# A change to a kernel

A Trainium2 kernel in raw Bass. Each change is traced through the code before it is run; then its result is given, and at the end why.

## The inputs

From the reference program:

~~~python
kernel_name = 'mk_conv_attn_hybrid_d2_conv_nchw512_r4_289ad9'
~~~

The reference program's inputs, by name, type and shape:

~~~text
x: float32 [16, 128, 16, 16]
L0_conv_Wq: float32 [16, 128]
L0_conv_bq: float32 [16]
L0_conv_Wk: float32 [16, 128]
L0_conv_bk: float32 [16]
L0_conv_Wv: float32 [128, 128]
L0_conv_bv: float32 [128]
L0_conv_gamma: float32 [1]
L1_attn_Wq: float32 [128, 128]
L1_attn_Wk: float32 [128, 128]
L1_attn_Wv: float32 [128, 128]
L1_attn_Wo: float32 [128, 128]
L1_ffn_router_w: float32 [128, 8]
L1_ffn_router_b: float32 [8]
L1_ffn_w1: float32 [8, 128, 256]
L1_ffn_b1: float32 [8, 256]
L1_ffn_wg: float32 [8, 256, 256]
L1_ffn_bg: float32 [8, 256]
L1_ffn_wv: float32 [8, 256, 256]
L1_ffn_bv: float32 [8, 256]
L1_ffn_w2: float32 [8, 256, 128]
L1_ffn_b2: float32 [8, 128]
~~~

## The kernel

This version passes the check below. Parts that the changes do not touch are left out, as marked.

~~~python
from contextlib import ExitStack
import concourse.bass as bass
import numpy as np
from concourse import mybir
F32 = mybir.dt.float32
F32R = mybir.dt.float32r
BF16 = mybir.dt.bfloat16
U32 = mybir.dt.uint32
I32 = mybir.dt.int32
ALU = mybir.AluOpType
ACT = mybir.ActivationFunctionType
AX = mybir.AxisListType
B = 16
C = 128
N = 256
P = 128
TPB = N // P
NT = B * TPB
TOK = B * N
KD = 16
H = 8
HD = 16
E = 8
TOP = 2
FF = 256
# ... lines 26 to 30 left out
QROWS = STACK + 3
# ... lines 32 to 34 left out
ROW = C + 2
PAIR = 2 * P
SLOTS = TOK + PAIR
MAXT = TOK // PAIR
# ... lines 39 to 45 stand in the diff
PADS = E + SPARE
FIRST_COLS = (("gavg", P), ("ident", P), ("wkv", C + KD), ("wq", KD), ("bkv", C + KD), ("bq", 1), ("gamma", 1))
LATER_COLS = (("lower", P), ("awq", C), ("awk", C), ("awv", C), ("awo", 2 * C), ("rw", E), ("rb", E),
              ("target", 2 * NT), ("prefer", E), ("first_slot", E), ("step", MAXT), ("upto", E * E),
              ("tile_no", ST), ("powers", 8))
N_FIRST = sum(n for _, n in FIRST_COLS)
N_COLS = N_FIRST + sum(n for _, n in LATER_COLS)
def need(eng, sem, items, per=1, cap=None):
    v = items * per
    if isinstance(v, int):
        if cap is not None:
            v = min(v, cap * per)
        if v <= 0:
            return
    eng.wait_ge(sem, v)
def done(eng, sem, images, per=1, extra=0):
    v = images * per + extra
    if isinstance(v, int):
        v = min(v, B * per)
        if v <= 0:
            return
    eng.wait_ge(sem, v)
def waits_after(eng, met, waits, most=None):
# ... lines 69 to 93 left out
def at_step(t, at):
    return isinstance(t, int) and t == at
def within(j):
    return not isinstance(j, int) or 0 <= j < ST
def pick(t, i, n=1):
    return t[:, bass.ds(i, n), :].rearrange("p a n -> p (a n)")
def steps(eng, step, last):
    for t in range(FIRST):
        step(t, t % 2)
    with eng.Fori(FIRST, LAST - 1, 2) as i:
        for u in range(2):
# ... lines 105 to 114 stand in the diff
    pad.view(np.uint32)[:, :, C + 1] = TOP * TOK + np.arange(PADS * PAIR).reshape(PADS, PAIR)
    tok = NT * row[:, None, None] + np.arange(NT)[None, None, :] + TOK * np.arange(TOP)[None, :, None]
# ... lines 117 to 126 left out
def hybrid_block(nc, x, cols, w1_t, b1, wg, bg, wv, bv2, w2, b2, pad, out):
    ctx = ExitStack()
    with ctx:
        def sb(name, shape, dt=F32):
            return ctx.enter_context(nc.sbuf_tensor(name, shape, dt))
# ... lines 132 to 135 left out
        X = sb("X", [P, B, N])
        T = sb("T", [P, NT, C])
        A = sb("A", [P, E, 2 * FF])
        bias = sb("bias", [P, E, 4])
        w2s = sb("w2s", [P, E, FF // P, C])
        b2s = sb("b2s", [P, E, C])
# ... lines 142 to 144 left out
        ones = sb("ones", [P, P], BF16)
# ... lines 146 to 156 left out
        kvT = [sb(f"kvT{p}", [P, TPB, C + KD]) for p in range(2)]
# ... lines 158 to 175 left out
        oT = [sb(f"oT{p}", [P, 16, 32]) for p in range(2)]
        rden = [sb(f"rden{p}", [P, 16]) for p in range(2)]
        onrm = [sb(f"onrm{p}", [P, 16, 32]) for p in range(2)]
# ... lines 179 to 197 left out
        mask = [sb(f"mask{p}", [P, TPB, E], BF16) for p in range(2)]
        cum = [sb(f"cum{p}", [P, TPB, E], BF16) for p in range(2)]
# ... lines 200 to 203 left out
        bgvr = sb("bgvr", [4 * E, P])
# ... lines 205 to 224 stand in the diff
        prob = sb("prob", [P, H, TPB, N])
        MX = [ps(f"MX{i}", [P, 2, N]) for i in range(2)]
        EX = [ps(f"EX{i}", [P, 2, N]) for i in range(2)]
        PV = ps("PV", [P, 2, N])
        W = [ps(f"W{i}", [P, 512]) for i in range(3)]
        scr = nc.dram_tensor("qk_parts", (B, 6, P, N), BF16, kind="Internal").ap()
        slots = nc.dram_tensor("slots", (E * SLOTS + SPARE * PAIR, ROW), F32, kind="Internal").ap()
        res = nc.dram_tensor("res", (TOP * TOK + PADS * PAIR, C), F32, kind="Internal").ap()
        rows2 = [r[:, 0, :, 0:C] for r in rows]
        at, col = 0, {}
# ... lines 235 to 237 left out
        gavg, ident, wkv, wq, bkv_b = (col[k] for k in ("gavg", "ident", "wkv", "wq", "bkv"))
# ... lines 239 to 244 left out
        slot_step = col["step"]
        upto_c = col["upto"]
        tile_no = col["tile_no"]
        powers = col["powers"]
# ... lines 249 to 257 stand in the diff
        sg = [halves(t) for t in rest]
        gT = [sb(f"gT{p}", [P, FF // P, PAIR]) for p in range(2)]
        yb = [sb(f"yb{p}", [P, 2, C]) for p in range(2)]
# ... lines 261 to 275 stand in the diff
            g_eps g_rstd g_shift idb_ok xn_ok xs_ok kv_mm kv_ok q_mm q_ok vk_mm vk_ok out_mm x1_ok
            t1_mm T_ok bn1 agg1 nm1_ok ve1_ok rs1_ok nb1_ok tn1_ok t2_mm xnT_ok qk_mm hi_ok rest_ok
            mid_ok lo_ok v_mm v_ok vaug_ok parts_st stack_ld mx_mm mx_ok mp0 mr0 mp1 mp2 mT_mm mT_ok
# ... lines 279 to 285 stand in the diff
        s = {n: sem(n) for n in names}
        def pad_slots(eng, experts, pad_ok):
            eng.wait_ge(s["cnt_ok"], 1)
            for e in experts:
                n_e = eng.value_load(cnt_i[0:1, e:e + 1], min_val=0, max_val=TOK)
                eng.dma_start(slots[bass.ds(n_e + e * SLOTS, PAIR), :], pad[e]).then_inc(s[pad_ok], 16)
# ... lines 292 to 296 left out
        def _(sp):
# ... lines 298 to 316 left out
            def step(t, p):
# ... lines 318 to 345 left out
                                 parts[q][:]).then_inc(s["parts_st"], 16)
# ... lines 347 to 366 stand in the diff
                sp.wait_ge(s[f"res_st{lane}"], 32 * len(range(lane, ST, 4)))
            sp.wait_ge(s["xs_ok"], B)
            sp.wait_ge(s["pv_mm"], 2 * B)
# ... lines 370 to 381 left out
        def _(pool):
# ... lines 383 to 398 left out
            def scatter_rows(b, q, n):
                done_after(pool, met, (s["route"], b + 1, ROUTE), (s["copy_ok"], b + 1),
                           (s["tag_ok"], b + 1), (s["gate_ok"], b + 1))
                for k in range(TPB):
# ... lines 403 to 408 stand in the diff
                if live(b):
# ... lines 410 to 441 left out
                    root(b, q, nm1, ve1, rs1, nb1, "nm1_ok", "ve1_ok", "rs1_ok", "nb1_ok", "tn1_ok")
# ... lines 443 to 448 stand in the diff
                pool.tensor_tensor(rs[q][:], ve[q][:], neg_half[:, 0:TPB], ALU.pow).then_inc(s[rs_ok], 1)
                done(pool, s[nm_ok], b + 1)
# ... lines 451 to 462 stand in the diff
            act.dma_start(cs[:, N_FIRST:], cols[:, N_FIRST:]).then_inc(s["c_ld"], 16)
            def head_exp(b, h):
                done(act, s["ex_mm"], b, H, h + 1)
                done(act, s["pv_mm"], b - 1, 2, h // 4 + 1)
                act.activation(prob[:, h, :, :], EX[h % 2][:], ACT.Exp, scale=SCALE).then_inc(s["ex_ok"], 1)
# ... lines 468 to 473 left out
            def norm_plus_x(b, p):
                done(act, s["x1_ok"], b - 1)
                act.activation(xs[p][:], pick(X, b), ACT.Identity, scale=grstd1[:, bass.ds(b, 1)],
                               bias=gshift[:, bass.ds(b, 1)]).then_inc(s["xs_ok"], 1)
            def layer_norm(b, q, rs, nb, tn, nb_ok, tn_ok, used):
                done_after(act, (s["c_ld"], 16), (s[nb_ok], b + 1), (s[used], b - 1))
# ... lines 480 to 485 stand in the diff
# ... lines 486 to 498 left out
                if live(b):
                    done(act, s["vk_mm"], b + 1)
                    done(act, s["out_mm"], b - 1)
                    act.activation(vkz[q][0:KD, :], W[1][0:KD, 0:C], ACT.Copy,
# ... lines 503 to 508 stand in the diff
                b, q = t - 1, o
                if live(b):
                    done(act, s["qk_mm"], b + 1)
                    done(act, s["parts_st"], b - 1, 16)
                    act.copy(part(parts[q], 0), halves(W[0])).then_inc(s["hi_ok"], 1)
# ... lines 514 to 535 left out
                if live(b):
                    done(act, s["v_mm"], b + 1)
                    done(act, s["vaug_ok"], b - RING + 1)
                    act.copy(pick(vring, b % RING), W[2][:, 0:N]).then_inc(s["v_ok"], 1)
                b, q = t - 6, p
                if live(b):
                    done(act, s["route"], b, ROUTE, 1)
# ... lines 543 to 548 stand in the diff
                b, q = t, p
                if live(b):
                    done(act, s["t1_mm"], b + 1)
                    act.copy(pick(T, TPB * b, TPB), W[2][:, 0:N]).then_inc(s["T_ok"], 1)
# ... lines 553 to 569 left out
                if live(b):
# ... lines 571 to 610 stand in the diff
        @block.vector
        def _(dve):
# ... lines 613 to 641 left out
            def group_scales(lo, hi, again):
# ... lines 643 to 646 left out
                dve.tensor_scalar(grstd1[:, v], grstd[:, v], 1.0, None, ALU.add).then_inc(s["g_shift"], 1)
# ... lines 648 to 651 left out
# ... lines 652 to 657 stand in the diff
                return v.broadcast_to([P, v.shape[1], n])
            def along(v, k):
                return v.rearrange("p (o n) -> p o n", o=1).broadcast_to([P, k, v.shape[1]])
# ... lines 661 to 710 left out
            def send_to_slots(b, q):
# ... lines 712 to 715 left out
                for c in range(2):
                    dve.tensor_tensor(pickd[q][:, c], onehot[q][:, c], slot[q][:], ALU.mult).then_inc(s["route"], 1)
                rows_sent(dve, b - 2, q)
                done(dve, s["route"], b, ROUTE, ROUTE - 1)
                with nc.allow_low_precision(reason="slots are whole numbers, summed in float32"):
# ... lines 721 to 726 stand in the diff
                done(dve, s["mx_mm"], b, H, c + 1)
                if c == 0:
                    done(dve, s["mp2"], b - 1)
                dve.tensor_reduce(mneg[p][:, 2 * pair:2 * pair + 2, k], MX[c % 2][:], AX.X, ALU.max,
                                  negate=True).then_inc(s["mx_ok"], 1)
            def stats(b, q, st, ag, ve, nm, ready, bn, agg, ve_ok, nm_ok, used, route):
# ... lines 733 to 742 left out
                dve.tensor_scalar(nm[q][:], ag[q][:, :, 0], -1.0, None, ALU.mult).then_inc(s[nm_ok], 1)
            def step(t, p):
                o = 1 - p
                m = live(t - 3)
                def row_maxima(*cs):
# ... lines 748 to 753 stand in the diff
# ... lines 754 to 759 left out
                if live(b):
                    done(dve, s["pv_mm"], b + 1, 2)
                    done(dve, s["onrm_ok"], b - 1)
                    dve.transpose(oT[q][:].rearrange("p a r -> p (a r)"),
                                  PV[:].rearrange("p a n -> p (a n)")).then_inc(s["oT_ok"], 1)
                    done(dve, s["oT_ok"], b + 1)
# ... lines 766 to 771 stand in the diff
                    done(dve, s["onrm_ok"], b + 1)
# ... lines 773 to 778 stand in the diff
# ... lines 779 to 792 left out
                def maximum(c):
                    next(route, None)
# ... lines 795 to 800 stand in the diff
# ... lines 801 to 803 left out
                    dve.tensor_tensor(x1[q][:], W[1][:, 0:N], xs[q][:], ALU.add).then_inc(s["x1_ok"], 1)
# ... lines 805 to 822 left out
                if at_step(t, 1):
# ... lines 824 to 831 stand in the diff
                    dve.wait_ge(s["bgvT_ok"], 1)
                if folds(t):
# ... lines 834 to 895 stand in the diff
                v = slice(g * (NT // 8), (g + 1) * (NT // 8))
                dve.tensor_tensor(y0[:, v, :], y0[:, v, :], y1[:, v, :], ALU.add).then_inc(s["sum"], 1)
        @block.tensor
        def _(pe):
# ... lines 900 to 933 left out
            def weigh(b, q, g):
# ... lines 935 to 938 left out
                for k in range(TPB):
                    for j in range(4):
                        mm = pe.matmul(PV[32 * j:32 * j + 32, g, :], vaug[q][:, k, 4 * g + j, :],
                                       prob[:, 4 * g + j, k, :], start=(k == 0), stop=(k == TPB - 1))
# ... lines 943 to 948 stand in the diff
# ... lines 949 to 973 left out
                if live(b):
# ... lines 975 to 977 left out
                    pe.matmul(W[2][:, 0:TPB * E], tri[:], mask[q][:].rearrange("p k e -> p (k e)"),
# ... lines 979 to 984 stand in the diff
# ... lines 985 to 1001 left out
                if live(b):
# ... lines 1003 to 1005 left out
                    done(pe, s["route"], t - 7, ROUTE, ROUTE - 3)
# ... lines 1007 to 1012 stand in the diff
                    pe.matmul(W[0][:, 0:N], awq, xnT[q][:], start=True, stop=True)
                    pe.matmul(W[0][:, N:2 * N], awk, xnT[q][:], start=True, stop=True).then_inc(s["qk_mm"], 1)
# ... lines 1015 to 1021 left out
                if live(b):
# ... lines 1023 to 1026 left out
                    for k in range(TPB):
# ... lines 1028 to 1033 stand in the diff
                    done(pe, s["q_ok"], t + 1)
# ... lines 1035 to 1042 left out
                if live(b):
# ... lines 1044 to 1046 left out
                    pe.matmul(W[1][:, 0:N], vkz[q][:], qz[q][:], start=True, stop=True).then_inc(s["out_mm"], 1)
                exps(1)
# ... lines 1049 to 1054 stand in the diff
                    for k in range(TPB):
# ... lines 1056 to 1083 left out
                if folds(t):
                    done(pe, s["t2_ok"], t - 4)
                    done(pe, s["rest_ok"], t)
                    for n in range(4):
                        for k in range(FF // P):
# ... lines 1089 to 1137 stand in the diff
                for k in range(4):
# ... lines 1139 to 1177 left out
~~~

## The check

Each version is built for the chip and then run in the instruction-level simulator with its race detector on. The run must end, and the outputs must be finite and agree with the reference within bounds. A version can fail by a data race, a semaphore race, a deadlock, NaN or inf, wrong values, a read of memory that it has not written, or a refusal by the build. The simulator fills memory that was never written with NaN and refuses most reads of bytes that still belong to an earlier tile.

## Change 1, to the kernel above

~~~diff
--- before.py
+++ after.py
@@ -39,7 +39,14 @@
 ST = 39
 assert ST >= (TOP * TOK + E * (PAIR - 1)) // PAIR
 LANES = 12
-WORDS = -(-ST // 8)
+EARLY = 16
+SEEN = 12
+assert EARLY <= -(-(TOP * SEEN * N - E * (PAIR - 1)) // PAIR) and EARLY % 8 == 0
+LATE = ST - EARLY
+EARLY_WORDS = EARLY // 8
+WORDS = -(-LATE // 8)
+TAB_STEP = SEEN + 7
+RES_STEP = {0: 20, 1: 20, 2: 21, 3: 21, 4: 21, 5: 21, 6: 21}
 ROUTE = 22
 GN_FIRST = 4
 SPARE = ST - TOP * TOK // PAIR
@@ -105,10 +112,17 @@
             step(i + u, u)
     for t in range(LAST, last):
         step(t, t % 2)
-def expert_words(eng, packed):
-    return [eng.value_load(packed[0:1, g:g + 1], min_val=0, max_val=E ** 8 - 1) for g in range(WORDS)]
+def expert_words(eng, packed, n):
+    return [eng.value_load(packed[0:1, g:g + 1], min_val=0, max_val=E ** 8 - 1) for g in range(n)]
 def expert_of(eng, words, j):
-    return eng.snap((words[j // 8] // E ** (j % 8)) % E)
+    g = j // 8 if j < EARLY else EARLY_WORDS + (j - EARLY) // 8
+    return eng.snap((words[g] // E ** (j % 8)) % E)
+def tile_banks(MX, EX, PV, W, j):
+    early = j < EARLY
+    gate = EX[j % 2][:]
+    val = MX[1][:] if early or j % 2 == 1 else W[0][:].rearrange("p (a n) -> p a n", a=2)
+    y = PV[:].rearrange("p a n -> p (a n)") if early else W[1 + j % 2][:]
+    return gate, val, y[:, 0:2 * C].rearrange("p (k c) -> p k c", c=C)
 def constants():
     row = np.arange(P)
     pad = np.zeros((PADS, PAIR, ROW), np.float32)
@@ -205,20 +219,41 @@
         bgvT = sb("bgvT", [P, 4 * E])
         w1s = sb("w1s", [P, FF // P, C])
         wgv = sb("wgv", [P, FF // P, 2 * FF])
+        e_cend = sb("e_cend", [P, E], BF16)
+        e_cnt = sb("e_cnt", [P, E])
+        e_cmp = sb("e_cmp", [P, E, MAXT])
+        e_full = sb("e_full", [P, E])
+        e_upto = sb("e_upto", [P, E, E])
+        e_ends = sb("e_ends", [P, E])
+        e_past = sb("e_past", [P, EARLY, E])
+        e_pastn = sb("e_pastn", [P, EARLY, E])
+        e_te = sb("e_te", [P, EARLY])
+        e_tstart = sb("e_tstart", [P, EARLY])
+        e_toff = sb("e_toff", [P, EARLY])
+        e_toff2 = sb("e_toff2", [P, EARLY])
+        e_te8 = sb("e_te8", [P, EARLY_WORDS, 8])
+        e_packed = sb("e_packed", [P, EARLY_WORDS], I32)
+        e_table = sb("e_table", [P, EARLY], I32)
+        e_start = sb("e_start", [P, E])
+        e_upper = sb("e_upper", [P, E])
+        taken = sb("taken", [P, E + 1])
+        step_of = sb("step_of", [P, E])
+        left = sb("left", [P, E])
+        shift = sb("shift", [P, E])
         cend = sb("cend", [P, E], BF16)
         cnt = sb("cnt", [P, E])
         cnt_i = sb("cnt_i", [P, E], I32)
         tiles_e = sb("tiles_e", [P, E])
         upto = sb("upto", [P, E, E])
         ends = sb("ends", [P, E])
-        te = sb("te", [P, ST])
-        tstart = sb("tstart", [P, ST])
-        toff = sb("toff", [P, ST])
-        toff2 = sb("toff2", [P, ST])
+        te = sb("te", [P, LATE])
+        tstart = sb("tstart", [P, LATE])
+        toff = sb("toff", [P, LATE])
+        toff2 = sb("toff2", [P, LATE])
         te1 = sb("te1", [P, WORDS * 8])
         te8 = sb("te8", [P, WORDS, 8])
         packed = sb("packed", [P, WORDS], I32)
-        table_b = sb("table_b", [P, ST], I32)
+        table_b = sb("table_b", [P, LATE], I32)
         qst = sb("qst", [P, RING, H * N], BF16)
         kst = sb("kst", [P, RING, H * N], BF16)
         vring = sb("vring", [P, RING, TPB * C])
@@ -249,9 +284,9 @@
         bgv = bgvT[:].rearrange("p (n e k) -> p e n k", n=2, e=E)
         def pair_of_rows(t, flat):
             return t[:].rearrange(flat)[:, 0:2 * ROW].rearrange("p (k c) -> p k c", c=ROW)
-        xt = ([pair_of_rows(t, "p k n -> p (k n)") for t in kvT] + [pair_of_rows(t, "p a r -> p (a r)") for t in oT]
-              + [pair_of_rows(t, "p a r -> p (a r)") for t in onrm]
-              + [sb(f"xt{p}", [P, 2, ROW])[:] for p in range(LANES - 6)])
+        xt = ([sb(f"xt{p}", [P, 2, ROW])[:] for p in range(LANES - 6)]
+              + [pair_of_rows(t, "p k n -> p (k n)") for t in kvT] + [pair_of_rows(t, "p a r -> p (a r)") for t in oT]
+              + [pair_of_rows(t, "p a r -> p (a r)") for t in onrm])
         target = [t[:, :, C + 1:C + 2].bitcast(U32) for t in xt]
         xT = [sb(f"xT{p}", [P, PAIR]) for p in range(2)]
         Ae = [sb(f"Ae{p}", [P, 2 * FF]) for p in range(2)]
@@ -261,15 +296,14 @@
         ys = [sb(f"ys{p}", [P, 2, C]) for p in range(4)]
         y0 = X[:].rearrange("p b n -> p (b n)").rearrange("p (t c) -> p t c", c=C)
         spare = prob[:].rearrange("p h k n -> p (h k n)")
-        past = spare[:, 0:ST * E].rearrange("p (j e) -> p j e", e=E)
-        pastn = spare[:, ST * E:2 * ST * E].rearrange("p (j e) -> p j e", e=E)
+        past = spare[:, 0:LATE * E].rearrange("p (j e) -> p j e", e=E)
+        pastn = spare[:, ST * E:ST * E + LATE * E].rearrange("p (j e) -> p j e", e=E)
         cmp_ = spare[:, 2 * ST * E:2 * ST * E + E * MAXT].rearrange("p (e j) -> p e j", e=E)
         y1 = prob[:].rearrange("p h k n -> p (h k n)").rearrange("p (t c) -> p t c", c=C)
         banks = [t[:].rearrange("p a n -> p (a n)") for t in (*MX, *EX)] + [
             PV[:].rearrange("p a n -> p (a n)"), W[0][:], W[1][:], W[2][:]]
-        gate_b = [t[:] for t in EX]
-        val_b = [PV[:], W[0][:].rearrange("p (a n) -> p a n", a=2)]
-        y_b = [W[1 + p][:, 0:2 * C].rearrange("p (k c) -> p k c", c=C) for p in range(2)]
+        def tile_psum(j):
+            return tile_banks(MX, EX, PV, W, j)
         fin = [t[:].rearrange("p r n -> p (r n)").bitcast(F32)[:, 0:B // 2 * N].rearrange("p (b n) -> p b n", n=N)
                for t in (qst, kst)]
         names = """x_ld0 x_ld1 x_ld2 x_ld3 f_ld c_ld z_pool z_dve g_bn g_ag g_sq g_m2 g_mm g_all g_sqm g_var
@@ -279,7 +313,7 @@
             mrow_ld ex_mm ex_ok pv_mm oT_ok rden_ok onrm_ok ao_ok wo_mm t2_ok bn2 agg2 nm2_ok ve2_ok
             rs2_ok nb2_ok tn2_ok t3_mm x2T_ok rt_mm lg_ok z_cum ones_ok w_ld fold_ld bgv_ld bgvT_mm bgvT_ok
             fold_mm A_ok fbias_mm bias_ok route lexp_ok rank_mm copy_ok tag_ok gate_ok
-            row_st0 row_st1 cend_ok cnt_mm cnt_ok tab tab_ok pad_st pad2_st slot_ld0 slot_ld1
+            row_st0 row_st1 e_cend_ok e_cnt_mm e_cnt_ok e_tab e_tab_ok taken_ok cend_ok cnt_mm cnt_ok tab tab_ok pad_st slot_ld0 slot_ld1
             slot_ld2 slot_ld3 slot_ld4 slot_ld5 slot_ld6 slot_ld7 slot_ld8 slot_ld9 slot_ld10 slot_ld11 xT_mm xT_ok Ae_ok gate_mm val_mm sg_ok gT_ok
             y_mm yb_ok ys_ok b2_ld res_st0 res_st1 res_st2 res_st3 sum fin_mm fin_ok out_st
             y_ld0 y_ld1 y_ld2 y_ld3""".split()
@@ -347,20 +381,26 @@
                 if folds(t) and folds(t + 1):
                     load_expert(t + 1)
             steps(sp, step, B + 5)
-            pad_slots(sp, range(E // 2), "pad_st")
+            sp.wait_ge(s["e_tab_ok"], 2)
             sp.wait_ge(s["vk_mm"], B)
-            sp.wait_ge(s["pad_st"], 16 * (E // 2 + 1))
-            sp.wait_ge(s["pad2_st"], 16 * (E // 2))
             for p in range(2):
-                sp.wait_ge(s[f"row_st{p}"], 16 * 4 * B // 2)
-            sp.wait_ge(s["tab_ok"], 2)
-            sp.wait_ge(s["onrm_ok"], B)
-            sp.wait_ge(s["ao_ok"], B)
+                sp.wait_ge(s[f"row_st{p}"], 16 * 4 * SEEN // 2)
             for j in range(ST):
+                if j == 8:
+                    sp.wait_ge(s["onrm_ok"], B)
+                    sp.wait_ge(s["ao_ok"], B)
+                if j == LANES:
+                    pad_slots(sp, range(E), "pad_st")
+                if j == EARLY:
+                    sp.wait_ge(s["pad_st"], 16 * (E + 1))
+                    for p in range(2):
+                        sp.wait_ge(s[f"row_st{p}"], 16 * 4 * B // 2)
+                    sp.wait_ge(s["tab_ok"], 2)
                 if j >= LANES:
                     i = j - LANES
                     sp.wait_ge(s[f"res_st{i % 4}"], 32 * (i // 4 + 1))
-                first = sp.value_load(table_b[0:1, j:j + 1], min_val=0, max_val=E * SLOTS + (SPARE - 1) * PAIR)
+                at = e_table[0:1, j:j + 1] if j < EARLY else table_b[0:1, j - EARLY:j - EARLY + 1]
+                first = sp.value_load(at, min_val=0, max_val=E * SLOTS + (SPARE - 1) * PAIR)
                 sp.dma_start(xt[j % LANES], slots[bass.ds(first, PAIR), :].rearrange("(p k) c -> p k c", k=2)
                              ).then_inc(s[f"slot_ld{j % LANES}"], 16)
             for lane in range(4):
@@ -403,6 +443,12 @@
                     pool.indirect_dma_start(
                         out=slots, out_offset=bass.IndirectOffsetOnAxis(ap=dest[q][:, n, k:k + 1], axis=0),
                         in_=rows[q][:, n, k, :], in_offset=None).then_inc(s[f"row_st{q}"], 16)
+            def res_rows(j):
+                for k in range(2):
+                    pool.wait_ge(s["ys_ok"], 2 * j + k + 1)
+                    pool.indirect_dma_start(
+                        out=res, out_offset=bass.IndirectOffsetOnAxis(ap=target[j % LANES][:, k, :], axis=0),
+                        in_=ys[j % 4][:, k, :], in_offset=None).then_inc(s[f"res_st{j % 4}"], 16)
             def step(t, p):
                 o = 1 - p
                 b, q = t - 5, o
@@ -443,6 +489,9 @@
                 b, q = t - 5, o
                 if live(b):
                     root(b, q, nm2, ve2, rs2, nb2, "nm2_ok", "ve2_ok", "rs2_ok", "nb2_ok", "tn2_ok")
+                for j in range(ST):
+                    if at_step(t, RES_STEP.get(j)):
+                        res_rows(j)
             def root(b, q, nm, ve, rs, nb, nm_ok, ve_ok, rs_ok, nb_ok, used):
                 done(pool, s[used], b - 1, TPB)
                 done(pool, s[ve_ok], b + 1)
@@ -451,12 +500,8 @@
                 done(pool, s[rs_ok], b + 1)
                 pool.tensor_tensor(nb[q][:], nm[q][:], rs[q][:], ALU.mult).then_inc(s[nb_ok], 1)
             steps(pool, step, B + 7)
-            for j in range(ST):
-                for k in range(2):
-                    pool.wait_ge(s["ys_ok"], 2 * j + k + 1)
-                    pool.indirect_dma_start(
-                        out=res, out_offset=bass.IndirectOffsetOnAxis(ap=target[j % LANES][:, k, :], axis=0),
-                        in_=ys[j % 4][:, k, :], in_offset=None).then_inc(s[f"res_st{j % 4}"], 16)
+            for j in range(len(RES_STEP), ST):
+                res_rows(j)
         @block.scalar
         def _(act):
             act.dma_start(cs[:, 0:N_FIRST], cols[:, 0:N_FIRST]).then_inc(s["f_ld"], 16)
@@ -480,6 +525,40 @@
                 for k in range(TPB):
                     act.activation(tn[:, k, :], pick(T, TPB * b + k), ACT.Identity, scale=rs[q][:, k:k + 1],
                                    bias=nb[q][:, k:k + 1]).then_inc(s[tn_ok], 1)
+            words = []
+            def tile_inputs(i):
+                if within(i):
+                    act.wait_ge(s["xT_mm"], i + 1)
+                    need(act, s["val_mm"], i - 1)
+                    act.copy(xT[i % 2][:], MX[0][:, 0, :]).then_inc(s["xT_ok"], 1)
+            def tile_gates(j):
+                if within(j):
+                    q = j % 2
+                    e = expert_of(act, words, j)
+                    need(act, s["gT_ok"], j - 1, 2)
+                    act.wait_ge(s["gate_mm"], j + 1)
+                    for k in range(2):
+                        act.activation(sg[q][:, k, :], tile_psum(j)[0][:, k, :], ACT.Silu,
+                                       bias=bias[:, bass.ds(e, 1), k:k + 1].rearrange("p o n -> p (o n)")
+                                       ).then_inc(s["sg_ok"], 1)
+            def tile_rows(i):
+                if within(i):
+                    if i >= 4:
+                        act.wait_ge(s[f"res_st{i % 4}"], 32 * (i // 4))
+                    act.wait_ge(s["yb_ok"], i + 1)
+                    for k in range(2):
+                        act.activation(ys[i % 4][:, k, :], yb[i % 2][:, k, :], ACT.Copy,
+                                       scale=xt[i % LANES][:, k, C:C + 1]).then_inc(s["ys_ok"], 1)
+            def tile(j):
+                if j not in (EARLY - 2, EARLY - 1):
+                    tile_inputs(j + 2)
+                tile_gates(j)
+                tile_rows(j - 1)
+                if j == EARLY - 2:
+                    act.wait_ge(s["tab_ok"], 2)
+                    words.extend(expert_words(act, packed, WORDS))
+                if j in (EARLY - 2, EARLY - 1):
+                    tile_inputs(j + 2)
             def step(t, p):
                 o = 1 - p
                 e = live(t - 4)
@@ -503,6 +582,8 @@
                                    scale=gamma_c).then_inc(s["vk_ok"], 1)
                 b, q = t - 6, p
                 if live(b):
+                    if at_step(t, 21):
+                        tile(3)
                     done(act, s["t3_mm"], b + 1)
                     done(act, s["rt_mm"], b - 1)
                     act.copy(x2T[q][:], W[2][:, 0:N]).then_inc(s["x2T_ok"], 1)
@@ -543,6 +624,14 @@
                     for k in range(TPB):
                         act.activation(lexp[q][:, k, :], lg[q][:, k, :], ACT.Exp,
                                        bias=lneg[q][:, k, :]).then_inc(s["lexp_ok"], 1)
+                if at_step(t, 20):
+                    act.wait_ge(s["e_tab_ok"], 2)
+                    words.extend(expert_words(act, e_packed, EARLY_WORDS))
+                    for j in range(3):
+                        tile(j)
+                if at_step(t, 21):
+                    for j in range(4, 9):
+                        tile(j)
                 if e:
                     for h in range(3):
                         head_exp(t - 4, h)
@@ -571,40 +660,19 @@
                     done(act, s["mT_mm"], b + 1)
                     done(act, s["mrow_ld"], b - 1, 48)
                     act.copy(mrow[q][:], W[2][0:3 * H * TPB, 0:P // 2].bitcast(BF16)).then_inc(s["mT_ok"], 1)
+                if at_step(t, 19):
+                    act.wait_ge(s["lo_ok"], B)
+                    act.wait_ge(s["bias_ok"], E)
+                    tile(-2)
+                    tile(-1)
             act.wait_ge(s["f_ld"], 16)
             act.wait_ge(s["c_ld"], 16)
             act.wait_ge(s["g_shift"], 2)
             norm_x(0, 0)
             norm_plus_x(0, 0)
             steps(act, step, B + 6)
-            pad_slots(act, range(E // 2, E), "pad2_st")
-            act.wait_ge(s["tab_ok"], 2)
-            words = expert_words(act, packed)
-            act.wait_ge(s["lo_ok"], B)
-            act.wait_ge(s["bias_ok"], E)
-            for j in range(-2, ST + 1):
-                i, q = j + 2, j % 2
-                if within(i):
-                    need(act, s["xT_mm"], i + 1)
-                    need(act, s["val_mm"], i - 1)
-                    act.copy(xT[q][:], MX[q][:, 0, :]).then_inc(s["xT_ok"], 1)
-                i, q = j, j % 2
-                if within(i):
-                    e = expert_of(act, words, i)
-                    need(act, s["gT_ok"], i - 1, 2)
-                    act.wait_ge(s["gate_mm"], i + 1)
-                    for k in range(2):
-                        act.activation(sg[q][:, k, :], gate_b[q][:, k, :], ACT.Silu,
-                                       bias=bias[:, bass.ds(e, 1), k:k + 1].rearrange("p o n -> p (o n)")
-                                       ).then_inc(s["sg_ok"], 1)
-                i, q = j - 1, (j - 1) % 2
-                if within(i):
-                    if i >= 4:
-                        act.wait_ge(s[f"res_st{i % 4}"], 32 * (i // 4))
-                    act.wait_ge(s["yb_ok"], i + 1)
-                    for k in range(2):
-                        act.activation(ys[i % 4][:, k, :], yb[q][:, k, :], ACT.Copy,
-                                       scale=xt[i % LANES][:, k, C:C + 1]).then_inc(s["ys_ok"], 1)
+            for j in range(9, ST + 1):
+                tile(j)
             for n, bank in enumerate(banks):
                 act.wait_ge(s["fin_mm"], n + 1)
                 act.copy(pick(fin[n // 4], 2 * (n % 4), 2), bank).then_inc(s["fin_ok"], 1)
@@ -652,6 +720,7 @@
             dve.tensor_copy(idb[:], ident).then_inc(s["idb_ok"], 1)
             group_scales(0, GN_FIRST, 0)
             dve.wait_ge(s["c_ld"], 16)
+            dve.wait_ge(s["b2_ld"], 16)
             dve.tensor_copy(tri[:], col["lower"]).then_inc(s["idb_ok"], 1)
             dve.wait_ge(s["z_cum"], 2)
             def over(v, n):
@@ -721,6 +790,69 @@
                     dve.tensor_reduce(dest[q][:].rearrange("p c k -> p (c k)"),
                                       pickd[q][:].rearrange("p c k e -> p (c k) e"), AX.X,
                                       ALU.add).then_inc(s["route"], 1)
+            words = []
+            def tile_weights(i):
+                if within(i):
+                    need(dve, s["val_mm"], i - 1)
+                    dve.tensor_copy(Ae[i % 2][:], pick(A, expert_of(dve, words, i))).then_inc(s["Ae_ok"], 1)
+            def tile_products(j):
+                if within(j):
+                    q = j % 2
+                    e = expert_of(dve, words, j)
+                    need(dve, s["y_mm"], j - 1)
+                    dve.wait_ge(s["val_mm"], j + 1)
+                    for k in range(2):
+                        dve.wait_ge(s["sg_ok"], 2 * j + k + 1)
+                        dve.scalar_tensor_tensor(gT[q][:, k, :], tile_psum(j)[1][:, k, :],
+                                                 bias[:, bass.ds(e, 1), 2 + k:3 + k].rearrange("p o n -> p (o n)"),
+                                                 sg[q][:, k, :], ALU.add, ALU.mult).then_inc(s["gT_ok"], 1)
+            def tile_rows(i):
+                if within(i):
+                    e = expert_of(dve, words, i)
+                    need(dve, s["ys_ok"], i - 1, 2)
+                    dve.wait_ge(s["y_mm"], i + 1)
+                    dve.tensor_tensor(yb[i % 2][:], tile_psum(i)[2], b2s[:, bass.ds(e, 1), :].broadcast_to([P, 2, C]),
+                                      ALU.add).then_inc(s["yb_ok"], 1)
+            def tile(j):
+                if j not in (EARLY - 2, EARLY - 1):
+                    tile_weights(j + 2)
+                tile_products(j)
+                tile_rows(j - 1)
+                if j == EARLY - 2:
+                    words.extend(expert_words(dve, packed, WORDS))
+                if j in (EARLY - 2, EARLY - 1):
+                    tile_weights(j + 2)
+            def table_of_full_tiles():
+                n_tab = [0]
+                def tab(ins):
+                    n_tab[0] += 1
+                    ins.then_inc(s["e_tab"], 1)
+                    dve.wait_ge(s["e_tab"], n_tab[0])
+                tab(dve.tensor_reduce(e_full[:], e_cmp[:], AX.X, ALU.add))
+                tab(dve.tensor_tensor(e_upto[:], along(e_full[:], E), upto_c.rearrange("p (a b) -> p a b", a=E),
+                                      ALU.mult))
+                tab(dve.tensor_reduce(e_ends[:], e_upto[:], AX.X, ALU.add))
+                tab(dve.tensor_tensor(e_past[:], tile_no[:, 0:EARLY].rearrange("p (j o) -> p j o", o=1)
+                                      .broadcast_to([P, EARLY, E]), along(e_ends[:], EARLY), ALU.is_ge))
+                tab(dve.tensor_reduce(e_te[:], e_past[:], AX.X, ALU.add))
+                tab(dve.tensor_tensor(e_pastn[:], e_past[:], along(e_full[:], EARLY), ALU.mult))
+                tab(dve.tensor_reduce(e_tstart[:], e_pastn[:], AX.X, ALU.add))
+                tab(dve.tensor_tensor(e_toff[:], tile_no[:, 0:EARLY], e_tstart[:], ALU.subtract))
+                tab(dve.tensor_scalar(e_toff2[:], e_toff[:], float(PAIR), None, ALU.mult))
+                dve.scalar_tensor_tensor(e_table[:], e_te[:], float(SLOTS), e_toff2[:], ALU.mult,
+                                         ALU.add).then_inc(s["e_tab_ok"], 1)
+                tab(dve.tensor_tensor(e_te8[:], e_te[:].rearrange("p (g u) -> p g u", u=8), along(powers, EARLY_WORDS),
+                                      ALU.mult))
+                with nc.allow_low_precision(reason="whole numbers below 2 ** 24, summed in float32"):
+                    dve.tensor_reduce(e_packed[:], e_te8[:], AX.X, ALU.add).then_inc(s["e_tab_ok"], 1)
+                tab(dve.tensor_tensor(e_start[:], e_ends[:], e_full[:], ALU.subtract))
+                tab(dve.tensor_scalar(e_upper[:], e_ends[:], float(EARLY), None, ALU.min))
+                tab(dve.memset(taken[:, E:E + 1], 0.0))
+                tab(dve.scalar_tensor_tensor(taken[:, 0:E], e_start[:], float(EARLY), e_upper[:], ALU.min,
+                                             ALU.subtract))
+                dve.tensor_tensor(step_of[:], taken[:, 0:E], taken[:, 1:E + 1], ALU.subtract).then_inc(s["taken_ok"], 1)
+                dve.wait_ge(s["e_tab_ok"], 2)
+                words.extend(expert_words(dve, e_packed, EARLY_WORDS))
             met = (s["x_ld0"], 16)
             def row_max(b, p, c):
                 k, pair = c // 4, c % 4
@@ -748,6 +880,9 @@
                     if m:
                         for c in cs:
                             row_max(t - 3, o, c)
+                if at_step(t, SEEN + 6):
+                    dve.tensor_tensor(e_cend[:], cum[(SEEN - 1) % 2][:, 1], mask[(SEEN - 1) % 2][:, 1],
+                                      ALU.add).then_inc(s["e_cend_ok"], 1)
                 row_maxima(0)
                 b, q = t, p
                 if live(b):
@@ -766,6 +901,8 @@
                     dve.reciprocal(rden[q][:], oT[q][:, :, HD]).then_inc(s["rden_ok"], 1)
                 if live(t - 7):
                     send_to_slots(t - 7, o)
+                if at_step(t, 21):
+                    tile(3)
                 row_maxima(1, 2)
                 b, q = t - 5, o
                 if live(b):
@@ -773,6 +910,15 @@
                     done(dve, s["wo_mm"], b - 1)
                     dve.transpose(ao[q][:].rearrange("p a n -> p (a n)"),
                                   onrm[q][:].rearrange("p a r -> p (a r)")).then_inc(s["ao_ok"], 1)
+                if at_step(t, SEEN + 6):
+                    dve.wait_ge(s["e_cnt_mm"], 1)
+                    dve.tensor_scalar(e_cnt[:], W[0][:, 0:E], 1.0 - PAIR, None, ALU.add).then_inc(s["e_cnt_ok"], 1)
+                    dve.wait_ge(s["e_cnt_ok"], 1)
+                    dve.tensor_tensor(e_cmp[:], e_cnt[:].rearrange("p (e o) -> p e o", o=1).broadcast_to([P, E, MAXT]),
+                                      along(slot_step, E), ALU.is_gt).then_inc(s["e_cnt_ok"], 1)
+                if at_step(t, SEEN + 7):
+                    dve.wait_ge(s["e_cnt_ok"], 2)
+                    table_of_full_tiles()
                 if at_step(t, 2):
                     group_variance(GN_FIRST, B, 1)
                 b, q = t - 1, o
@@ -795,6 +941,13 @@
                     row_maxima(c)
                     next(route, None)
                 next(route, None)
+                if at_step(t, 20):
+                    tile(0)
+                if at_step(t, 21):
+                    for j in range(4, 9):
+                        tile(j)
+                        for _ in range(5):
+                            next(route, None)
                 row_maxima(3, 4)
                 b, q = t, p
                 if live(b):
@@ -824,8 +977,16 @@
                     channel_moments(GN_FIRST, B, 1)
                 if at_step(t, 2):
                     group_scales(GN_FIRST, B, 1)
+                if at_step(t, 20):
+                    tile(1)
+                    for _ in range(5):
+                        next(route, None)
+                    tile(2)
                 for _ in route:
                     pass
+                if at_step(t, 19):
+                    tile(-2)
+                    tile(-1)
                 if at_step(t, 0):
                     dve.wait_ge(s["bgvT_mm"], 1)
                     dve.tensor_copy(bgvT[:], MX[1][:, 0, 0:4 * E]).then_inc(s["bgvT_ok"], 1)
@@ -834,62 +995,48 @@
                     need(dve, s["fbias_mm"], t + 1)
                     dve.tensor_tensor(bias[:, t, :].rearrange("p (n k) -> p n k", n=2),
                                       W[0][:, 0:4].rearrange("p (n k) -> p n k", n=2), bgv[:, t], ALU.add).then_inc(s["bias_ok"], 1)
+                if at_step(t, 21):
+                    dve.tensor_tensor(cend[:], cum[1][:, 1], mask[1][:, 1], ALU.add).then_inc(s["cend_ok"], 1)
             steps(dve, step, B + 7)
             n_tab = [0]
             def tab(ins):
                 n_tab[0] += 1
                 ins.then_inc(s["tab"], 1)
                 dve.wait_ge(s["tab"], n_tab[0])
-            dve.tensor_tensor(cend[:], cum[1][:, 1], mask[1][:, 1], ALU.add).then_inc(s["cend_ok"], 1)
             dve.wait_ge(s["cnt_mm"], 1)
             dve.wait_ge(s["pv_mm"], 2 * B)
             tab(dve.tensor_copy(cnt[:], W[0][:, 0:E]))
             dve.tensor_copy(cnt_i[:], cnt[:]).then_inc(s["cnt_ok"], 1)
+            tile(9)
             tab(dve.tensor_tensor(cmp_, cnt[:].rearrange("p (e o) -> p e o", o=1).broadcast_to([P, E, MAXT]),
                                   along(slot_step, E), ALU.is_gt))
             tab(dve.tensor_reduce(tiles_e[:], cmp_, AX.X, ALU.add))
-            tab(dve.tensor_tensor(upto[:], along(tiles_e[:], E), upto_c.rearrange("p (a b) -> p a b", a=E),
-                                  ALU.mult))
+            dve.wait_ge(s["taken_ok"], 1)
+            tab(dve.tensor_tensor(left[:], tiles_e[:], taken[:, 0:E], ALU.add))
+            tile(10)
+            tab(dve.tensor_tensor(upto[:], along(left[:], E), upto_c.rearrange("p (a b) -> p a b", a=E), ALU.mult))
+            tab(dve.tensor_tensor(shift[:], left[:], step_of[:], ALU.subtract))
             tab(dve.tensor_reduce(ends[:], upto[:], AX.X, ALU.add))
-            tab(dve.tensor_tensor(past, tile_no.rearrange("p (j o) -> p j o", o=1).broadcast_to([P, ST, E]),
-                                  along(ends[:], ST), ALU.is_ge))
+            tab(dve.tensor_tensor(past, tile_no[:, 0:LATE].rearrange("p (j o) -> p j o", o=1)
+                                  .broadcast_to([P, LATE, E]), along(ends[:], LATE), ALU.is_ge))
             tab(dve.tensor_reduce(te[:], past, AX.X, ALU.add))
-            tab(dve.tensor_tensor(pastn, past, along(tiles_e[:], ST), ALU.mult))
+            tile(11)
+            tab(dve.tensor_tensor(pastn, past, along(shift[:], LATE), ALU.mult))
             tab(dve.tensor_reduce(tstart[:], pastn, AX.X, ALU.add))
-            tab(dve.tensor_tensor(toff[:], tile_no, tstart[:], ALU.subtract))
+            tab(dve.scalar_tensor_tensor(toff[:], tile_no[:, 0:LATE], taken[:, 0:1], tstart[:], ALU.subtract,
+                                         ALU.subtract))
             tab(dve.tensor_scalar(toff2[:], toff[:], float(PAIR), None, ALU.mult))
             dve.scalar_tensor_tensor(table_b[:], te[:], float(SLOTS), toff2[:], ALU.mult,
                                      ALU.add).then_inc(s["tab_ok"], 1)
+            tile(12)
             tab(dve.memset(te1[:], 0.0))
-            tab(dve.tensor_scalar(te1[:, 0:ST], te[:], float(E - 1), None, ALU.min))
+            tab(dve.tensor_scalar(te1[:, 0:LATE], te[:], float(E - 1), None, ALU.min))
             tab(dve.tensor_tensor(te8[:], te1[:].rearrange("p (g u) -> p g u", u=8), along(powers, WORDS), ALU.mult))
             with nc.allow_low_precision(reason="whole numbers below 2 ** 24, summed in float32"):
                 dve.tensor_reduce(packed[:], te8[:], AX.X, ALU.add).then_inc(s["tab_ok"], 1)
             dve.wait_ge(s["tab_ok"], 2)
-            words = expert_words(dve, packed)
-            dve.wait_ge(s["b2_ld"], 16)
-            for j in range(-2, ST + 1):
-                i, q = j + 2, j % 2
-                if within(i):
-                    need(dve, s["val_mm"], i - 1)
-                    dve.tensor_copy(Ae[q][:], pick(A, expert_of(dve, words, i))).then_inc(s["Ae_ok"], 1)
-                i, q = j, j % 2
-                if within(i):
-                    e = expert_of(dve, words, i)
-                    need(dve, s["y_mm"], i - 1)
-                    dve.wait_ge(s["val_mm"], i + 1)
-                    for k in range(2):
-                        dve.wait_ge(s["sg_ok"], 2 * i + k + 1)
-                        dve.scalar_tensor_tensor(gT[q][:, k, :], val_b[q][:, k, :],
-                                                 bias[:, bass.ds(e, 1), 2 + k:3 + k].rearrange("p o n -> p (o n)"),
-                                                 sg[q][:, k, :], ALU.add, ALU.mult).then_inc(s["gT_ok"], 1)
-                i, q = j - 1, (j - 1) % 2
-                if within(i):
-                    e = expert_of(dve, words, i)
-                    need(dve, s["ys_ok"], i - 1, 2)
-                    dve.wait_ge(s["y_mm"], i + 1)
-                    dve.tensor_tensor(yb[q][:], y_b[q], b2s[:, bass.ds(e, 1), :].broadcast_to([P, 2, C]),
-                                      ALU.add).then_inc(s["yb_ok"], 1)
+            for j in range(13, ST + 1):
+                tile(j)
             for g in range(8):
                 if g % 2 == 0:
                     dve.wait_ge(s[f"y_ld{g // 2}"], 32)
@@ -943,6 +1090,50 @@
                 mm.then_inc(s["pv_mm"], 1)
             def folded(ok, t, per=1):
                 need(pe, ok, t if isinstance(t, int) else E, per, E)
+            words = []
+            def tile_inputs(i):
+                if within(i):
+                    pe.wait_ge(s[f"slot_ld{i % LANES}"], 16 * (i // LANES + 1))
+                    need(pe, s["xT_ok"], i)
+                    for k in range(2):
+                        mm = pe.transpose(MX[0][:, 0, k * P:(k + 1) * P], xt[i % LANES][:, k, 0:C], ident)
+                    mm.then_inc(s["xT_mm"], 1)
+            def tile_blocks(j):
+                if within(j):
+                    q = j % 2
+                    need(pe, s["sg_ok"], j - 1, 2)
+                    pe.wait_ge(s["Ae_ok"], j + 1)
+                    pe.wait_ge(s["xT_ok"], j + 1)
+                    gate, val, _ = tile_psum(j)
+                    for n in range(4):
+                        if n == 2:
+                            need(pe, s["gT_ok"], j if j < EARLY else j - 1, 2)
+                        mm = pe.matmul((gate, val)[n // 2][:, n % 2, :], Ae[q][:, n * P:(n + 1) * P], xT[q][:],
+                                       start=True, stop=True)
+                        if n % 2 == 1:
+                            mm.then_inc(s[("gate_mm", "val_mm")[n // 2]], 1)
+            def tile_rows(i):
+                if within(i):
+                    q = i % 2
+                    e = expert_of(pe, words, i)
+                    need(pe, s["yb_ok"], i if i < EARLY else i - 1)
+                    pe.wait_ge(s["gT_ok"], 2 * i + 2)
+                    for u in range(2):
+                        for k in range(FF // P):
+                            mm = pe.matmul(tile_psum(i)[2][:, u, :], gT[q][:, k, u * P:(u + 1) * P],
+                                           w2s[:, bass.ds(e, 1), k, :].rearrange("p o c -> p (o c)"),
+                                           start=(k == 0), stop=(k == FF // P - 1))
+                    mm.then_inc(s["y_mm"], 1)
+            def tile(j):
+                if j not in (EARLY - 2, EARLY - 1):
+                    tile_inputs(j + 2)
+                tile_blocks(j)
+                tile_rows(j - 1)
+                if j == EARLY - 2:
+                    pe.wait_ge(s["tab_ok"], 2)
+                    words.extend(expert_words(pe, packed, WORDS))
+                if j in (EARLY - 2, EARLY - 1):
+                    tile_inputs(j + 2)
             def step(t, p):
                 o = 1 - p
                 def maxima(*cs):
@@ -979,6 +1170,15 @@
                               start=True, stop=False)
                     pe.matmul(W[2][:, 0:TPB * E], ones[:], cum[q][:].rearrange("p k e -> p (k e)"),
                               start=False, stop=True).then_inc(s["rank_mm"], 1)
+                if at_step(t, SEEN + 6):
+                    pe.wait_ge(s["e_cend_ok"], 1)
+                    done(pe, s["t2_ok"], t - 5)
+                    pe.matmul(W[0][:, 0:E], ones[:], e_cend[:], start=True, stop=True).then_inc(s["e_cnt_mm"], 1)
+                if at_step(t, B + 6):
+                    pe.wait_ge(s["cend_ok"], 1)
+                    pe.wait_ge(s["t2_ok"], B)
+                    pe.matmul(W[0][:, 0:E], ones[:], cend[:], start=True, stop=True).then_inc(s["cnt_mm"], 1)
+                    tile(9)
                 if at_step(t, 2):
                     group_means(GN_FIRST, B, 1)
                 b, q = t - 1, o
@@ -1007,6 +1207,8 @@
                     for k in range(TPB):
                         mm = pe.transpose(W[2][:, k * P:(k + 1) * P], rows2[q][:, k, :], ident)
                     mm.then_inc(s["t3_mm"], 1)
+                if at_step(t, 21):
+                    tile(3)
                 b, q = t - 1, o
                 if live(b):
                     done(pe, s["xnT_ok"], b + 1)
@@ -1028,6 +1230,14 @@
                         mm = pe.matmul(W[1][:, k * E:(k + 1) * E], x2T[q][:, k * P:(k + 1) * P], rw,
                                        start=True, stop=True)
                     mm.then_inc(s["rt_mm"], 1)
+                if at_step(t, 20):
+                    pe.wait_ge(s["w_ld"], 16)
+                    pe.wait_ge(s["e_tab_ok"], 2)
+                    words.extend(expert_words(pe, e_packed, EARLY_WORDS))
+                    tile(0)
+                if at_step(t, 21):
+                    for j in range(4, 9):
+                        tile(j)
                 maxima(3)
                 b, q = t - 1, o
                 if live(b):
@@ -1049,6 +1259,8 @@
                 maxima(5)
                 b, q = t - 5, o
                 if live(b):
+                    if at_step(t, SEEN + 6):
+                        pe.wait_ge(s["e_cnt_ok"], 1)
                     done(pe, s["ao_ok"], b + 1)
                     done(pe, s["rest_ok"], t)
                     done(pe, s["t2_ok"], b)
@@ -1089,49 +1301,20 @@
                             mm = pe.matmul(W[0][:, n:n + 1], wgv[:, k, n * P:(n + 1) * P], b1c[:, t, k:k + 1],
                                            start=(k == 0), stop=(k == FF // P - 1))
                     mm.then_inc(s["fbias_mm"], 1)
+                if at_step(t, 19):
+                    done(pe, s["mx_ok"], B, H)
+                    tile(-2)
+                    tile(-1)
+                if at_step(t, 20):
+                    tile(1)
+                    tile(2)
             steps(pe, step, B + 7)
-            pe.wait_ge(s["cend_ok"], 1)
-            pe.wait_ge(s["t2_ok"], B)
-            pe.matmul(W[0][:, 0:E], ones[:], cend[:], start=True, stop=True).then_inc(s["cnt_mm"], 1)
-            pe.wait_ge(s["tab_ok"], 2)
-            pe.wait_ge(s["w_ld"], 16)
-            pe.wait_ge(s["bias_ok"], E)
-            words = expert_words(pe, packed)
-            for j in range(-2, ST + 1):
-                i, q = j + 2, j % 2
-                if within(i):
-                    pe.wait_ge(s[f"slot_ld{i % LANES}"], 16 * (i // LANES + 1))
-                    need(pe, s["xT_ok"], i - 1)
-                    for k in range(2):
-                        mm = pe.transpose(MX[q][:, 0, k * P:(k + 1) * P], xt[i % LANES][:, k, 0:C], ident)
-                    mm.then_inc(s["xT_mm"], 1)
-                i, q = j, j % 2
-                if within(i):
-                    need(pe, s["sg_ok"], i - 1, 2)
-                    pe.wait_ge(s["Ae_ok"], i + 1)
-                    pe.wait_ge(s["xT_ok"], i + 1)
-                    for n in range(4):
-                        if n == 2:
-                            need(pe, s["gT_ok"], i - 1, 2)
-                        o = (gate_b, val_b)[n // 2][q][:, n % 2, :]
-                        f = slice(n * P, (n + 1) * P)
-                        mm = pe.matmul(o, Ae[q][:, f], xT[q][:], start=True, stop=True)
-                        if n % 2 == 1:
-                            mm.then_inc(s[("gate_mm", "val_mm")[n // 2]], 1)
-                i, q = j - 1, (j - 1) % 2
-                if within(i):
-                    e = expert_of(pe, words, i)
-                    need(pe, s["yb_ok"], i - 1)
-                    pe.wait_ge(s["gT_ok"], 2 * i + 2)
-                    for u in range(2):
-                        for k in range(FF // P):
-                            mm = pe.matmul(y_b[q][:, u, :], gT[q][:, k, u * P:(u + 1) * P],
-                                           w2s[:, bass.ds(e, 1), k, :].rearrange("p o c -> p (o c)"),
-                                           start=(k == 0), stop=(k == FF // P - 1))
-                    mm.then_inc(s["y_mm"], 1)
-            free = ((s["xT_ok"], ST), (s["sg_ok"], 2 * ST), (s["gT_ok"], 2 * ST), (s["yb_ok"], ST))
+            for j in range(10, ST + 1):
+                tile(j)
+            free = ((s["xT_ok"], ST), (s["gT_ok"], 2 * ST), (s["sg_ok"], 2 * ST), (s["sg_ok"], 2 * ST),
+                    (s["yb_ok"], EARLY), (s["gT_ok"], 2 * ST), (s["yb_ok"], ST), (s["yb_ok"], ST))
             for n, bank in enumerate(banks):
-                pe.wait_ge(*free[n // 2])
+                pe.wait_ge(*free[n])
                 if n == 3:
                     for lane in range(4):
                         pe.wait_ge(s[f"res_st{lane}"], 32 * len(range(lane, ST, 4)))
~~~

### Trace

1. Hunks in order.
- Constants: EARLY=16, SEEN=12, LATE=23, EARLY_WORDS=2, WORDS=3, TAB_STEP, RES_STEP.
- `expert_words`, `expert_of`, `tile_banks`: word index; banks EX, MX[1], PV for j<16, then EX, W[0] or MX[1], and W[1 + j % 2].
- New SBUF `e_*`, `taken`, `step_of`, `left`, `shift`; `te`, `tstart`, `toff`, `toff2`, `table_b` shrink to 23.
- `xt`: private lanes 0-5, then kvT, oT, onrm. Spare views are shortened.
- Semaphores: adds e_cend_ok, e_cnt_mm, e_cnt_ok, e_tab, e_tab_ok, taken_ok; drops pad2_st.
- SP: loads start after the early table; pads at j=12; full waits at j=16.
- Pool: `res_rows` 0-1 in step 20, 2-6 in step 21, rest after.
- ACT, DVE, PE: tiles -2,-1 in step 19, 0-2 in 20, 3-8 in 21, later ones after or (PE tile 9) in step 22.
- DVE: early count in step 18, table in 19, cend at the end of 21, late table interleaved with tiles 9-12; b2_ld wait moves to the start.
- PE: count matmuls into W[0] in steps 18 and 22; final `free` list per bank.

2. Are there always 16 full tiles after 12 images? Assignments are 2*12*256=6144. With 8 partial tiles of at most 255, full tiles are at least 4104/256, so 17. `e_cnt` is count-255 and the test is `> slot_step`; taking steps of 256j, this means count >= 256(j+1), a full tile. Hence `e_te` is at most 7 and needs no clamp.

3. Late table algebra. `taken[e] = min(start,16) - min(ends,16)` is minus c_e, the tiles taken from expert e. `left = tiles_e + taken` is right in sign. `step_of[e] = taken[e]-taken[e+1] = c_{e+1}-c_e`. `shift = left-step_of`; summed over passed experts it gives L-(c_e-c_0). `toff = j - taken[0] - tstart = j + c_0 - L + c_e - c_0 = j - L + c_e`. For e=8 the memset gives c_8=0, so the offset runs from 0 in the spare area; SPARE=39-32=7 and total tiles are at least 32, so the top offset is 6. Words: j=16 gives word 2, power 0; j=38 gives word 2+22//8=4, power 6, equal to (38-16)%8. Five words exist in all. The packed maximum is 8^8-1, below 2^24.

4. Same-engine reads in the tables: each producer passes through `tab`, which waits for its own increment. `e_table` and `e_packed` are followed by `dve.wait_ge(s["e_tab_ok"], 2)`. `step_of` is read after `taken_ok` 1. `cnt_i` reads `cnt` after a tab wait.

5. Which image does `e_cend` see? Step 18 starts with `cum[11%2]`. ACT's lexp and PE's rt work use t-6, so image 11 was routed in step 17 and image 12 goes to the other parity. The final cend at step 21 sees image 15 in parity 1. Is the last cum write awaited before it? Formerly a whole step 22 stood between. The route body is left out, so this remains a risk: the Trainium skill's Vector page says its DRAIN does not make a same-engine read-after-write safe.

6. W[0] in step 18. PE waits `t2_ok` 13 and overwrites W[0]; image 12's reader is done. qk (t-1=17) is dead. DVE reads it and increments e_cnt_ok; the next W[0] user, wo of image 13, has `pe.wait_ge(s["e_cnt_ok"], 1)`. DVE's wait for e_cnt_mm comes after its ao transpose, and the PE matmul depends on e_cend from the step's start, so no cycle is seen. In step 22 PE waits t2_ok 16; early tiles never touch W.

7. First loads. SP waits e_tab_ok 2, vk_mm 16 and row_st 16*4*6=384 per parity. Could image 13's increments stand in for image 11's? `rows_sent(dve, b - 2, q)` precedes the computation of image 13's destinations, so its DMAs cannot start before that. Lanes 0-5 are private; 6-7 are kvT, covered by vk_mm 16; 8-11 wait for onrm_ok and ao_ok 16. These loads follow SP's step 20, whose body is left out.

8. Can step 19 stall? PE inputs(0) need slot_ld0; inputs(1) need xT_ok 1, from ACT's tile(-2). ACT's head exps for image 15 precede that. DVE's tile(-2), tile(-1) only copy Ae, with no wait. MX[0] is guarded by mx_ok 128.

9. Step 20. PE tile(0) needs xT_ok 2 for inputs(2), then Ae_ok 1 and xT_ok 1: all from step 19. It does not need DVE's tile(0), so PE reaches wo of image 15 freely. ACT tile(1) needs xT_mm 4 from PE tile(1), at the end of the PE step, behind wo (needs ao_ok 16, issued on DVE before tile(0)). Pool's res_rows(0), (1) stand at the step's end and need ys_ok 4, from ACT tile(2), which needs yb_ok 2 from DVE tile(2) and y_mm 2 from PE tile(2). No return edge to Pool appears.

10. PV in tile_rows(0): PE waits gT_ok 2. DVE issued those after `done(dve, s["oT_ok"], b + 1)`, which completes the PV transpose for image 15. Later writes wait `yb_ok` i. EX[j%2] waits sg_ok 2(j-1); MX[1] waits gT_ok 2j.

11. Step 21. PE order is t3_mm, tile(3), rt_mm; ACT order is tile(3), x2T, lexp, tiles 4-8. PE tile(3) needs no x2T_ok; rt_mm waits x2T after ACT tile(3), which waits yb_ok 3 from DVE tile(3), placed before image 15's routing. ACT rows(4) need res_st0 32, issued in Pool step 20; rows(7) need res 3, in Pool step 21.

12. Step 22 and on. PE issues cnt_mm before tile(9). tile(9) needs Ae_ok 10 (DVE tile(7)), gT_ok 18 and yb_ok 8 (DVE tile(8)). DVE copies cnt, releasing pad_slots at SP j=12. PE tile(12) needs inputs(14), lane 2 at 32, SP j=14 after res 2. Both ACT and PE wait tab_ok 2 in tile(14); DVE posts it after tile(12), whose PE side is complete. SP j=16 has pad_st 144 for nine DMAs, assuming the spare pad is one.

13. Bank switch. j=16 uses W[0] with gT_ok 30; the last reader was the cnt copy, finished under a tab wait. j=17 uses MX[1] after gT_ok 32, covering j=15. y of tile 16 uses W[1] and yb_ok 15 suffices. Final `free` matches bank order MX0, MX1, EX0, EX1, PV, W0, W1, W2.

14. Slot memory: early loads read full tiles made of rows of the first 12 images; later scatters and pads start at higher counts, so bytes are disjoint. Lane reuse waits `res_st` 32 per use, which follows every reader of the lane.

15. `b2_ld` is now awaited before the steps. Its issue is left out; if it depended on later DVE work the run would hang, but nothing printed shows that. PE's dropped bias wait guards no PE read; ACT keeps it in step 19, and w_ld stays before tile(0).

16. Weighing: no printed line yields a fault. The riskiest access is the early PV write, closed by gT_ok after the oT_ok wait. Residual risks are the unseen route body before cend (a race), the b2_ld issue, and SP's step 20 (a hang). The forecast is a pass.

Verdict before the run: it passes the check (chance of passing: 72 in 100).

### Result

The version failed with a data race.

~~~text
RaceCondition: Single-core race (core 0)
READ(cum1) without proper synchronization with prior op WRITE(cum1) which is DVE instruction #742, but this READ is only synchronized with DVE instructions through #741.
Prior Instruction I-5751 : DVE TensorTensor wait:S[route]>=259 out=[dt.bfloat16@cum1_set+8:[[16, 128], [1, 8]]] in=[dt.bfloat16@cum1_set:[[16, 128], [1, 8]], dt.bfloat16@mask1_set:[[16, 128], [1, 8]]] op=AluOpType.add  update:S[route]++1
Current Instruction I-5754 : DVE TensorTensor out=[dt.bfloat16@e_cend_set:[[8, 128], [1, 8]]] in=[dt.bfloat16@cum1_set+8:[[16, 128], [1, 8]], dt.bfloat16@mask1_set+8:[[16, 128], [1, 8]]] op=AluOpType.add  update:S[e_cend_ok]++1
~~~

## Trying a fix

Step 5 of the trace already found this fault for the final `cend`; its image 11 twin fires first. READ is `e_cend`, I-5754, covered through #741. WRITE is I-5751, #742, waiting for 259 = 11 * 22 + 17, so its increment gives 260. Both reads need their writer's count.

~~~diff
--- before.py
+++ after.py
@@ -882,4 +882,5 @@
                             row_max(t - 3, o, c)
                 if at_step(t, SEEN + 6):
+                    done(dve, s["route"], SEEN - 1, ROUTE, ROUTE - 4)
                     dve.tensor_tensor(e_cend[:], cum[(SEEN - 1) % 2][:, 1], mask[(SEEN - 1) % 2][:, 1],
                                       ALU.add).then_inc(s["e_cend_ok"], 1)
@@ -997,4 +998,5 @@
                                       W[0][:, 0:4].rearrange("p (n k) -> p n k", n=2), bgv[:, t], ALU.add).then_inc(s["bias_ok"], 1)
                 if at_step(t, 21):
+                    done(dve, s["route"], B - 1, ROUTE, ROUTE - 4)
                     dve.tensor_tensor(cend[:], cum[1][:, 1], mask[1][:, 1], ALU.add).then_inc(s["cend_ok"], 1)
             steps(dve, step, B + 7)
~~~

The waits ask for 260 and 348, the increments of the `cum` writes of images 11 and 15. A full 264 or 352 would hang, because `send_to_slots` adds the last route increments one step later. The count of four left for it (slot, two products, reduce) is likely, and 259 in the message supports it. The main remaining risk is another race or hang among the early tiles, which this stop at step 18 hid; passing is somewhat more likely than not. Chance of passing: 66 in 100.

The patched version passed the check.

The run confirms both waits together; neither hunk was tested alone, and the patched version was not run on a chip. The patch cures the reported fault: 260 is the count of that write's own increment, and the early count and table stay in place. That slot is one of the four later increments is a guess at left-out lines, marked likely. Step 5 had not found the fault for the final `cend`; it had named it as an open risk. The passing run reports no other fault.

## Why change 1 failed

The rule comes from the message and from the Trainium skill's Vector page: queue order does not make a same-engine read-after-write safe. Before the change, the only such add, `cend`, followed `steps(dve, step, B + 7)`, so the wait in step 22's `send_to_slots(15)`, for 15*22+21=351, covered it. That page measured stale tails on trn2 and says that one intervening DVE op removes them; the route body is left out, so whether a chip would be harmed here is open (not run).

The trace in hindsight. Step 5 stood at the place and cited the right rule, but applied it only to `cend`. For `e_cend` it checked the parity and image of `cum[(SEEN - 1) % 2]`, never a wait. It then left the risk to the omitted route body, and step 16 ranked it as residual under a pass.

The new block opens with the add and has no `done`, and no printed line between the end of step 17's routing and that add waits on `route`. The route body that holds the write is left out, so the printed code alone does not rule out a wait at its end; the message settles that no wait covers the write. The printed route wait that covers the write, `done(dve, s["route"], b, ROUTE, ROUTE - 1)` in `send_to_slots(t - 7, o)`, runs later in the same step. The change moved `cend` from behind that wait to the end of step 21, ahead of step 22's call. Step 4 checked same-engine reads only inside the tables and skipped these inputs. The patched version has a wait at both places. Step 16's "no printed line yields a fault" is therefore false.

To carry over. When a DVE read of a DVE result is added or moved earlier, find the semaphore wait or explicit drain on DVE that covers the producing write and check that it is issued before the read; one that comes after the read, even in the same step, does not count.
